# A change to a kernel

A Trainium2 kernel in raw Bass. Each change is traced through the code before it is run; then its result is given, and at the end why.

## The inputs

From the reference program:

~~~python
kernel_name = 'mk_lm_tower_d1_tok_ids1024_r4_bceca1'
~~~

The reference program's inputs, by name, type and shape:

~~~text
x: int32 [16, 256]
L0_tok_W: float32 [256, 50257]
L0_tok_b: float32 [256]
L0_attn_in_proj_weight: float32 [768, 256]
L0_attn_in_proj_bias: float32 [768]
L0_attn_out_proj_weight: float32 [256, 256]
L0_attn_out_proj_bias: float32 [256]
L0_ffn_W1: float32 [1024, 256]
L0_ffn_b1: float32 [1024]
L0_ffn_W2: float32 [256, 1024]
L0_ffn_b2: float32 [256]
~~~

## The kernel

This version passes the check below. Parts that the changes do not touch are left out, as marked.

~~~python
import numpy as np
import concourse.bass as bass
from concourse import mybir
from contextlib import ExitStack
F32 = mybir.dt.float32
F16 = mybir.dt.float16
BF16 = mybir.dt.bfloat16
I32 = mybir.dt.int32
ALU = mybir.AluOpType
ACT = mybir.ActivationFunctionType
X = mybir.AxisListType.X
P = 128
S, B, E = 16, 256, 256
NH, HD = 16, 16
FF = 4 * E
VOCAB = 50257
KT = E // P
T = 2
CT = T * P
TOK = S * B
NC = TOK // CT
G = P // 32
HQ = 4
HALVES = 2
NBLK = T * KT
BW = HQ * 32
SW = NBLK * BW
VW = HD + 1
NX = KT * G * HALVES
FB = FF // P
BT = 4
NB = TOK // (BT * P)
SCALE = HD ** -0.5
EPS = 1e-5
CTX_ONES = 2.0 ** 8
W_TOP = 2.0 ** 12
WARMUP = 28
FAR = -1e30
PIECE = 512
N_PIECES = 2 * KT * FF // PIECE
COL_BQ, COL_BK, COL_BV, COL_B1, COL_HEAD = 0, 2, 10, 12, 20
N_COLS = COL_HEAD + HQ
ROW_TOK, ROW_BO, ROW_B2 = 0, 1, 2
BANK_K = 2
BANK_Q = 3
BANK_UP = 4
BANK_FF = 6
ON_ACT = 4
W_ORDER = (1, 0, 2, 3)
BY_PE = 4
def build(nc, idx, table, rows, cols, wq, wk, wv, wo, w1, w2, ident, mask_l, mask_r, out):
    with ExitStack() as ctx:
        def sb(name, shape, dt=F32):
            return ctx.enter_context(nc.sbuf_tensor(name, shape, dt))
        def sem(name):
            return ctx.enter_context(nc.semaphore(name))
# ... lines 57 to 79 left out
        ones = sb("ones", [P, P])
# ... lines 81 to 116 left out
        ps = ctx.enter_context(nc.psum_tensor("ps", [P, 8, 512], F32))
# ... lines 118 to 128 left out
        vx_landed = [sem(f"vx_landed{i}") for i in range(2)]
        y_added = [sem(f"y_added{i}") for i in range(2)]
        y_stored = [sem(f"y_stored{i}") for i in range(2)]
        n2_landed = sem("n2_landed")
# ... lines 133 to 148 left out
        (n2t_done, n2t_hi, n2t_lo) = (sem(n) for n in ("n2t_done", "n2t_hi", "n2t_lo"))
        (k_done, q_done, v_done, kx_ready, kx_first, qs_ready, vs_ready) = (
            sem(n) for n in ("k_done", "q_done", "v_done", "kx_ready", "kx_first", "qs_ready", "vs_ready"))
        (scores_done, max_done, shift_done, exp_done, probt_ready, ctx_done, inv_done, ctxn_ready, ctxt_ready,
         ctxhi_ready, ctxlo_ready, attn_done, h1_ready) = (
            sem(n) for n in ("scores_done", "max_done", "shift_done", "exp_done", "probt_ready", "ctx_done", "inv_done",
                             "ctxn_ready", "ctxt_ready", "ctxhi_ready", "ctxlo_ready", "attn_done", "h1_ready"))
        (up_done, gelu_done, hi_cast, hi_copied, lo_done, down_done, y_ready) = (
            sem(n) for n in ("up_done", "gelu_done", "hi_cast", "hi_copied", "lo_done", "down_done", "y_ready"))
        def live(c):
            return 0 <= c < NC
        def tile(c, t):
            return slice((c * T + t) * E, (c * T + t + 1) * E)
        def chunk(c):
            return slice(c * T * E, (c + 1) * T * E)
        def landings1(c):
            return 32 * len(range(BY_PE + (c - BY_PE) % 3, c + 1, 3))
        def ring(c):
            return (c % 4) * CT
        def up_block(s):
            return (s - 3) // 2 if s >= 3 and s % 2 == 1 else None
        def down_block(s):
            return (s - 4) // 2 if s >= 4 and s % 2 == 0 else None
        def bank_out(c):
            return BANK_FF + 1 if c < 3 else BANK_Q
        def bank_v(c):
            return BANK_UP + 1 if c == 0 else BANK_Q
        def bank_turned(c):
            return BANK_FF + 1 if c == 1 else BANK_FF
        def bank_k(c, g):
            return 1 if c == 0 and g == 1 else BANK_K
        def rank(i):
            return W_ORDER.index(i)
        LAST = NB - 1
        def cast_on_dve(m):
            return 2 if m == LAST - 1 else ON_ACT
        def casts_ahead(m):
            return sum(cast_on_dve(i) for i in range(m))
        block = ctx.enter_context(nc.Block())
        @block.sync
        def _(sp):
            def prefill(c):
                sp.dma_start(hid[:, chunk(c)], rows[:, ROW_TOK, :]).then_inc(prefilled[c], 16)
            sp.dma_start(idx_sb[:], idx).then_inc(idx_landed, 16)
            prefill(0)
            sp.dma_start(w4[:, 1], wk).then_inc(w_landed[1], 16)
            sp.dma_start(w4[:, 2], wv).then_inc(w_landed[2], 16)
            prefill(1)
            prefill(2)
            sp.dma_start(bo_sb[:], rows[:, ROW_BO, 0:E]).then_inc(bo_landed, 16)
            sp.wait_ge(gathered[0], 16 * T)
            sp.wait_ge(gathered[1], 16 * T)
            prefill(3)
            def n1_turned(c):
                sp.wait_ge(n1lo_ready, c - BY_PE + 1)
                sp.wait_ge(v_done, c - 2)
                for t in range(T):
                    sp.dma_start_transpose(n1_t[:, c % 3, :, t * P:(t + 1) * P],
                                           n1_parts[:, c % 2, t].rearrange("p l e -> p (l e)"))\
                        .then_inc(n1_landed[c % 3], 16)
            def n2_turned(c):
                sp.wait_ge(n2lo_ready, c - 1)
                if c >= 4:
                    sp.wait_ge(up_done, FB * (c // 2 - 1))
                for t in range(T):
                    at = ring(c) + t * P
                    sp.dma_start_transpose(n2_t[:, :, at:at + P], n2_parts[:, t].rearrange("p l e -> p (l e)"))\
                        .then_inc(n2_landed, 16)
            def values_placed(c):
                sp.wait_ge(vs_ready, c + 1)
                if c >= 2:
                    sp.wait_ge(ctx_done, c - 1)
                else:
                    sp.wait_ge(v_ones_ready, 1)
                    sp.wait_ge(v_cleared, 1)
                for g in range(G):
                    rows32 = slice(32 * g, 32 * g + 32)
                    sp.dma_start(v_x[rows32, c % 2, :, g].rearrange("p t h x -> p t (h x)"),
                                 v_sb[rows32, c % 2].rearrange("p t h x -> p t (h x)")).then_inc(vx_landed[c % 2], 16)
            out_v = out.rearrange("(c t p) e -> c p t e", t=T, p=P)
            def store(m, p):
                c = 2 * m + p
                if m < LAST - 1:
                    sp.wait_ge(y_added[p], 16 * (m + 1))
                    sp.dma_start(out_v[c], hid[:, chunk(c)].rearrange("p (t e) -> p t e", t=T))\
                        .then_inc(y_stored[p], 16)
                    return
                sp.wait_ge(y_ready, c + 1)
                sp.dma_start(out_v[c], y[:, p]).then_inc(y_stored[p], 16)
            sp.wait_ge(gathered[2], 16 * T)
            values_placed(0)
            prefill(4)
            sp.dma_start(w12[:, 0, :], w1).then_inc(wff_landed[0], 16)
            prefill(5)
            for s in range(NC):
                if down_block(s - 1) is not None:
                    store(down_block(s - 1), 0)
                    store(down_block(s - 1), 1)
                if live(s + 1):
                    values_placed(s + 1)
                if s == 0:
                    sp.dma_start(w12[:, 1, :], w2).then_inc(wff_landed[1], 16)
                    prefill(6)
                if live(s + 7):
                    prefill(s + 7)
                if s >= 3:
                    n2_turned(s - 1)
                if BY_PE <= s + 3 < NC:
                    n1_turned(s + 3)
            n2_turned(NC - 1)
            for p in range(2):
                store(LAST - 1, p)
            for t in range(BT):
                sp.wait_ge(y_ready, 2 * LAST + t + 1)
                sp.dma_start(out_v[2 * LAST + t // T, :, t % T, :], y[:, t // T, t % T, :])\
                    .then_inc(y_stored[t // T], 16)
            for p in range(2):
                sp.wait_ge(y_stored[p], 16 * (LAST + T))
        @block.gpsimd
        def _(pool):
            def gather(c, ts=range(T)):
                if ts[0] == 0:
# ... lines 271 to 291 left out
            def add_output_bias(c):
                pool.wait_ge(n1_ready, c + 1)
                if c == 0:
                    pool.wait_ge(bo_ready, 1)
                nc.gpsimd.dma_start(hid[:, chunk(c)], bo_all[:], accum_op=ALU.add).then_inc(bo_added[c % 4], 16)
            def add_down_bias(c):
                pool.wait_ge(n2_ready, c + 1)
                nc.gpsimd.dma_start(hid[:, chunk(c)], rows[:, ROW_B2, :], accum_op=ALU.add)\
                    .then_inc(b2_added[c % 4], 16)
            def low_part1(c):
                pool.wait_ge(n1hi_ready, c - BY_PE + 1)
                nc.gpsimd.tensor_tensor(n1_parts[:, c % 2, :, 1, :], n1[:], n1_parts[:, c % 2, :, 0, :], ALU.subtract)\
                    .then_inc(n1lo_ready, 1)
            def add_down(m, p):
                c = 2 * m + p
                pool.wait_ge(y_ready, c + 1)
                pool.wait_ge(b2_added[c % 4], 16 * (c // 4 + 1))
                nc.gpsimd.dma_start(hid[:, chunk(c)], y[:, p].rearrange("p t e -> p (t e)"), accum_op=ALU.add)\
                    .then_inc(y_added[p], 16)
# ... lines 311 to 361 left out
        def _(dve):
            def statistics1(c):
                dve.wait_ge(gathered[c], 16 * T)
                for t in range(T):
                    last = nc.vector.bn_stats(stats1[:, c % 2, t, :], hid[:, tile(c, t)])
                last.then_inc(stats1_done, 1)
            def aggregate1(c):
                dve.wait_ge(stats1_done, c + 1)
                for t in range(T):
                    last = nc.vector.bn_aggr(mom1[:, c % 2, t, :], stats1[:, c % 2, t, :])
                last.then_inc(moments1, 1)
            def normalise1(c):
                dve.wait_ge(rstd1_ready, c + 1)
                if 1 <= c <= BY_PE:
                    dve.wait_ge(n1t_done, c)
                if c > BY_PE:
                    dve.wait_ge(n1lo_ready, c - BY_PE)
                for t in range(T):
                    last = nc.vector.tensor_scalar(n1[:, t, :], hid[:, tile(c, t)], mom1[:, c % 2, t, 0:1],
                                                   rstd1[:, c % 2, t:t + 1], ALU.subtract, ALU.mult)
                last.then_inc(n1_ready, 1)
            def low_turned1(c):
                dve.wait_ge(n1t_hi, c + 1)
                nc.vector.tensor_tensor(n1_t[:, c % 3, KT:2 * KT, :],
                                        ps[:, bank_turned(c), :].rearrange("p (k n) -> p k n", k=KT),
                                        n1_t[:, c % 3, 0:KT, :], ALU.subtract).then_inc(n1t_lo, 1)
            def low_part1(c):
                dve.wait_ge(n1hi_ready, c - BY_PE + 1)
                nc.vector.tensor_tensor(n1_parts[:, c % 2, :, 1, :], n1[:], n1_parts[:, c % 2, :, 0, :], ALU.subtract)\
                    .then_inc(n1lo_ready, 1)
            def residual(c):
                dve.wait_ge(bo_added[c % 4], 16 * (c // 4 + 1))
                dve.wait_ge(attn_done, c + 1)
                nc.vector.scalar_tensor_tensor(hid[:, chunk(c)], ps[:, bank_out(c), :], o_down[:], hid[:, chunk(c)],
                                               ALU.mult, ALU.add).then_inc(h1_ready, 1)
            def statistics2(c):
                dve.wait_ge(h1_ready, c + 1)
                for t in range(T):
                    last = nc.vector.bn_stats(stats2[:, t, :], hid[:, tile(c, t)])
                last.then_inc(stats2_done, 1)
            def aggregate2(c):
                dve.wait_ge(stats2_done, c + 1)
                for t in range(T):
                    last = nc.vector.bn_aggr(mom2[:, t, :], stats2[:, t, :])
                last.then_inc(moments2, 1)
            def normalise2(c):
                dve.wait_ge(rstd2_ready, c + 1)
                if 1 <= c <= 2:
                    dve.wait_ge(n2t_done, c)
                if c >= 3:
                    dve.wait_ge(n2hi_ready, c - 2)
                for t in range(T):
                    last = nc.vector.tensor_scalar(n2[:, t, :], hid[:, tile(c, t)], mom2[:, t, 0:1],
                                                   rstd2[:, t:t + 1], ALU.subtract, ALU.mult)
                last.then_inc(n2_ready, 1)
            def low_part2(c):
                dve.wait_ge(n2hi_ready, c - 1)
                nc.vector.tensor_tensor(n2_parts[:, :, 1, :], n2[:], n2_parts[:, :, 0, :], ALU.subtract)\
                    .then_inc(n2lo_ready, 1)
            def low_turned2(c):
                dve.wait_ge(n2t_hi, c + 1)
                nc.vector.tensor_tensor(n2_t[:, KT:2 * KT, ring(c):ring(c) + CT],
                                        ps[:, BANK_FF, :].rearrange("p (k n) -> p k n", k=KT),
                                        n2_t[:, 0:KT, ring(c):ring(c) + CT], ALU.subtract).then_inc(n2t_lo, 1)
            def softmax_top(c):
                dve.wait_ge(scores_done, c + 1)
                by_head = ps_scores.rearrange("p r (h k) -> p r h k", k=32)
                nc.vector.tensor_reduce(row_max[:], by_head, X, ALU.max).then_inc(max_done, 1)
                dve.wait_ge(max_done, c + 1)
                if c >= 1:
                    dve.wait_ge(exp_done, c)
                nc.vector.tensor_tensor(shifted[:].rearrange("p r (h k) -> p r h k", k=32), by_head,
                                        row_max[:].unsqueeze(3).to_broadcast([P, HALVES, SW // 32, 32]), ALU.subtract)\
                    .then_inc(shift_done, 1)
            def turn_probs(c):
                dve.wait_ge(exp_done, c + 1)
                nc.vector.transpose(prob_t[:].rearrange("p r n -> p (r n)"), prob[:].rearrange("p r n -> p (r n)"))\
                    .then_inc(probt_ready, 1)
# ... lines 440 to 454 left out
            def low_context(c):
                dve.wait_ge(ctxhi_ready, c + 1)
                if c >= 1:
                    dve.wait_ge(attn_done, c)
                nc.vector.tensor_tensor(ctx_lo[:], ctx_t[:], ctx_hi[:], ALU.subtract).then_inc(ctxlo_ready, 1)
            def ternary(j):
                w, at = j * PIECE // (KT * FF), j * PIECE % (KT * FF)
                part = t12[:, w, at:at + PIECE]
                if at == 0:
                    dve.wait_ge(sign_ready, w + 1)
                nc.vector.scalar_tensor_tensor(part, sizes[:, w, at:at + PIECE], limit[:, w:w + 1], part,
                                               ALU.is_gt, ALU.mult).then_inc(tern_ready, 1)
            def weight_scale():
                for i in (0, 1, 2, 3):
                    dve.wait_ge(w_landed[i], 16)
                    nc.vector.tensor_reduce(w_max[:, i:i + 1], w4[:, i].rearrange("p k n -> p (k n)"), X, ALU.max,
                                            apply_absolute_value=True).then_inc(w_maxima, 1)
                dve.wait_ge(w_maxima, 4)
                nc.vector.tensor_reduce(w_max[:, 4:5], w_max[:, 0:4], X, ALU.max).then_inc(w_max_ready, 1)
# ... lines 474 to 476 left out
            def weight_powers():
                dve.wait_ge(w_all, 1)
                nc.vector.tensor_reduce(w_pow2[:], ps[:, BANK_FF, 0:P], X, ALU.max).then_inc(w_pow2_ready, 1)
                dve.wait_ge(w_pow2_ready, 1)
                nc.vector.tensor_scalar(w_pow2[:], w_pow2[:], 1e-30, None, ALU.max).then_inc(w_pow2_ready, 1)
# ... lines 482 to 492 left out
            def low_weight(i):
                dve.wait_ge(w_up_ready, 1)
                dve.wait_ge(w_hi_ready, rank(i) + 1)
                nc.vector.scalar_tensor_tensor(w_lo[:, i], w4[:, i], w_up[:], w_hi[:, i], ALU.mult, ALU.subtract)\
                    .then_inc(w_lo_ready, 1)
            def output_bias():
                dve.wait_ge(bo_landed, 16)
                dve.wait_ge(bvo_done, 1)
                nc.vector.tensor_tensor(bo_all[:].rearrange("p (t e) -> p t e", t=T),
                                        ps[:, BANK_UP, 0:E].unsqueeze(1).to_broadcast([P, T, E]),
                                        bo_sb[:].unsqueeze(1).to_broadcast([P, T, E]), ALU.add)\
                    .then_inc(bo_ready, 1)
            def limits():
                dve.wait_ge(abs_total, 1)
# ... lines 507 to 510 left out
                dve.wait_ge(limit_ready, 2)
            def parts(m, f):
                n = m * FB + f + 1
                if f < cast_on_dve(m):
                    dve.wait_ge(gelu_done, n)
                    if m >= 1:
                        dve.wait_ge(down_done, 2 * m)
                    if m == 0 and f == 0:
                        dve.wait_ge(tern_ready, N_PIECES)
                        dve.wait_ge(w_lo_ready, 4)
                        dve.wait_ge(bvo_done, 1)
                    nc.vector.tensor_copy(act_hi[:, f, :], act[:, f, :]).then_inc(hi_cast, 1)
                    dve.wait_ge(hi_cast, casts_ahead(m) + f + 1)
                else:
                    dve.wait_ge(hi_copied, m * FB - casts_ahead(m) + f - cast_on_dve(m) + 1)
                nc.vector.tensor_tensor(act_lo[:, f, :], act[:, f, :], act_hi[:, f, :], ALU.subtract)\
                    .then_inc(lo_done, 1)
            def finish(m, p):
                c = 2 * m + p
                dve.wait_ge(down_done, c + 1)
                dve.wait_ge(b2_added[c % 4], 16 * (c // 4 + 1))
                dve.wait_ge(y_added[p], 16 * m)
                nc.vector.tensor_tensor(y[:, p], ps[:, BANK_UP + T * p:BANK_UP + T * p + T, 0:E],
                                        hid[:, chunk(c)].rearrange("p (t e) -> p t e", t=T), ALU.add).then_inc(y_ready, 1)
# ... lines 535 to 542 left out
            def first_keys():
# ... lines 544 to 548 left out
                last.then_inc(kx_first, 1)
            nc.vector.memset(ones[:], 1.0).then_inc(ones_ready, 1)
            nc.vector.memset(v_sb[:, :, :, :, HD:VW], CTX_ONES).then_inc(v_ones_ready, 1)
            dve.wait_ge(ones_ready, 1)
# ... lines 553 to 602 left out
            aggregate1(5)
            low_turned2(0)
            softmax_top(2)
            residual(1)
# ... lines 607 to 613 left out
            low_context(2)
            normalise2(1)
            normalise1(5)
            aggregate1(6)
            low_turned2(1)
            limits()
            for j in range(N_PIECES // 2):
                ternary(j)
            for s in range(3, NC):
                m, n = up_block(s), down_block(s)
                softmax_top(s)
                if s == 3:
                    residual(s - 1)
                    ternary(4)
                elif n is not None:
                    parts(n, 3)
                    normalise2(s - 1)
                    if live(s + 3):
                        normalise1(s + 3)
                else:
                    normalise2(s - 1)
                turn_probs(s)
                if s == 3:
                    statistics2(s - 1)
                    aggregate2(s - 1)
                    low_part1(5)
                    ternary(5)
                elif n is not None:
                    parts(n, 4)
                    parts(n, 5)
                else:
                    if live(s + 3):
                        normalise1(s + 3)
                scale_context(s)
                turn_context(s)
                if n is not None:
                    parts(n, 6)
                elif s >= 4 and live(s + 4):
                    statistics1(s + 4)
                elif s == 3:
                    ternary(6)
                low_context(s)
                if s == 3:
                    ternary(7)
                    normalise2(s - 1)
                    normalise1(s + 3)
                    parts(m, 0)
                    low_part2(s - 1)
                    statistics1(s + 4)
                elif n is not None:
                    parts(n, 7)
                    low_part2(s - 1)
                    if live(s + 4):
                        statistics1(s + 4)
                else:
                    if live(s + 4):
                        aggregate1(s + 4)
                    parts(m, 0)
                    low_part2(s - 1)
                    parts(m, 1)
                    if s == NC - 1:
                        parts(m, 2)
                residual(s)
                statistics2(s)
                aggregate2(s)
                if s == 3:
                    parts(m, 1)
                if m is not None and s < NC - 1:
                    parts(m, 2)
                if live(s + 4) and (s == 3 or n is not None):
                    aggregate1(s + 4)
            parts(LAST - 1, 3)
            parts(LAST - 1, 4)
            normalise2(NC - 1)
            parts(LAST - 1, 5)
            low_part2(NC - 1)
            parts(LAST - 1, 6)
            parts(LAST - 1, 7)
            finish(LAST - 1, 0)
            finish(LAST - 1, 1)
            for f in range(FB):
                parts(LAST, f)
            for t in range(BT):
                finish_last(t)
        @block.scalar
        def _(act_e):
            act_e.dma_start(w4[:, 0], wq).then_inc(w_landed[0], 16)
            act_e.dma_start(w4[:, 3], wo).then_inc(w_landed[3], 16)
            act_e.dma_start(cols_sb[:], cols).then_inc(cols_landed, 16)
            act_e.dma_start(id_sb[:], ident).then_inc(const_landed, 16)
            act_e.dma_start(ml_sb[:], mask_l).then_inc(const_landed, 16)
            act_e.dma_start(mr_sb[:], mask_r).then_inc(const_landed, 16)
            act_e.wait_ge(ones_ready, 1)
            nc.scalar.activation(warm[:], ones[:, 0:1], ACT.Exp)
            nc.scalar.memzero(v_x[:]).then_inc(v_cleared, 1)
            def high_weight(i):
                act_e.wait_ge(w_up_ready, 1)
                nc.scalar.activation(w_hi[:, i], w4[:, i], ACT.Copy, scale=w_up[:]).then_inc(w_hi_ready, 1)
            def high_part1(c):
                act_e.wait_ge(n1_ready, c + 1)
                if c >= BY_PE + 2:
                    act_e.wait_ge(n1_landed[(c - 2) % 3], landings1(c - 2))
                nc.scalar.activation(n1_parts[:, c % 2, :, 0, :], n1[:], ACT.Copy).then_inc(n1hi_ready, 1)
            def high_part2(c):
                act_e.wait_ge(n2_ready, c + 1)
                if c >= 3:
                    act_e.wait_ge(n2_landed, 32 * (c - 2))
                nc.scalar.activation(n2_parts[:, :, 0, :], n2[:], ACT.Copy).then_inc(n2hi_ready, 1)
            def exponentials(c):
                act_e.wait_ge(shift_done, c + 1)
                if c >= 1:
                    act_e.wait_ge(probt_ready, c)
                nc.scalar.activation(prob[:], shifted[:], ACT.Exp, scale=SCALE).then_inc(exp_done, 1)
            def queries(c):
                act_e.wait_ge(q_done, c + 1)
                if c >= 2:
                    act_e.wait_ge(scores_done, c - 1)
                for g in range(KT):
                    last = nc.scalar.activation(q_t[:, c % 2, g, :], ps[:, BANK_Q, g * CT:(g + 1) * CT], ACT.Identity,
                                                bias=cols_sb[:, COL_BQ + g:COL_BQ + g + 1], scale=w_down[:])
                last.then_inc(qs_ready, 1)
            def keys(c, g):
                if g == 0:
                    act_e.wait_ge(k_done, c + 1)
                    if c == 0:
                        act_e.wait_ge(k_down_ready, 1)
                    if c >= 2:
                        act_e.wait_ge(scores_done, c - 1)
                for h in range(HQ):
                    col = COL_BK + g * HQ + h
                    last = nc.scalar.activation(k_x[:, c % 2, g, h, :], ps[:, BANK_K, g * CT:(g + 1) * CT],
                                                ACT.Identity, bias=cols_sb[:, col:col + 1], scale=k_down[:, h:h + 1])
                if g == KT - 1 or c == 0:
                    last.then_inc(kx_ready, 1)
            def values(c):
                act_e.wait_ge(v_done, c + 1)
                if c >= 2:
                    act_e.wait_ge(vx_landed[c % 2], 64 * (c // 2))
                nc.scalar.activation(v_sb[:, c % 2, :, :, 0:HD].rearrange("p t h d -> p (t h) d"),
                                     ps[:, bank_v(c), :].rearrange("p (n d) -> p n d", d=HD), ACT.Copy)\
                    .then_inc(vs_ready, 1)
            def high_context(c):
                act_e.wait_ge(ctxt_ready, c + 1)
                if c >= 1:
                    act_e.wait_ge(attn_done, c)
                nc.scalar.activation(ctx_hi[:], ctx_t[:], ACT.Copy).then_inc(ctxhi_ready, 1)
            def up_bank(m, f):
                return f % 4 if m == LAST else BANK_UP + f % 4
            def gelu(m, f):
                n = m * FB + f + 1
                act_e.wait_ge(up_done, n)
                if m == 0 and f == 4:
                    act_e.wait_ge(tern_ready, N_PIECES)
                if m >= 1:
                    act_e.wait_ge(lo_done, n - FB)
                nc.scalar.activation(act[:, f, :], ps[:, up_bank(m, f), :], ACT.Gelu,
                                     bias=cols_sb[:, COL_B1 + f:COL_B1 + f + 1]).then_inc(gelu_done, 1)
            def high_part(m, f):
                act_e.wait_ge(gelu_done, m * FB + f + 1)
                if m >= 1:
                    act_e.wait_ge(down_done, 2 * m)
                nc.scalar.activation(act_hi[:, f, :], act[:, f, :], ACT.Copy).then_inc(hi_copied, 1)
            def down_copied(m, p):
                act_e.wait_ge(down_done, 2 * m + p + 1)
                if m >= 1:
                    act_e.wait_ge(y_added[p], 16 * m)
                nc.scalar.activation(y[:, p], ps[:, BANK_UP + T * p:BANK_UP + T * p + T, 0:E], ACT.Copy)\
                    .then_inc(y_ready, 1)
            def high_turned2(c):
                act_e.wait_ge(n2t_done, c + 1)
                nc.scalar.activation(n2_t[:, 0:KT, ring(c):ring(c) + CT],
                                     ps[:, BANK_FF, :].rearrange("p (k n) -> p k n", k=KT), ACT.Copy)\
                    .then_inc(n2t_hi, 1)
            def magnitudes(w):
                act_e.wait_ge(wff_landed[w], 16)
                nc.scalar.activation(sizes[:, w, :], w12[:, w, :], ACT.Abs, accum_out=abs_sum[:, w:w + 1])\
                    .then_inc(abs_ready, 1)
            def signs(w):
                nc.scalar.activation(t12[:, w, :], w12[:, w, :], ACT.Sign).then_inc(sign_ready, 1)
            def high_turned1(c):
                act_e.wait_ge(n1t_done, c + 1)
                nc.scalar.activation(n1_t[:, c % 3, 0:KT, :], ps[:, bank_turned(c), :].rearrange("p (k n) -> p k n", k=KT),
                                     ACT.Copy).then_inc(n1t_hi, 1)
            high_weight(1)
            high_weight(0)
            high_weight(2)
            high_weight(3)
            high_turned1(0)
            keys(0, 0)
            queries(0)
            values(0)
            high_turned1(1)
            for s in range(NC):
                m, n = up_block(s), down_block(s)
                if m is None and n is None:
                    exponentials(s)
                    if s + 2 < BY_PE:
                        high_turned1(s + 2)
                    keys(s + 1, 0)
                    queries(s + 1)
                    keys(s + 1, 1)
                    high_context(s)
                    values(s + 1)
                    if s == 1:
                        magnitudes(0)
                    if s >= 1:
                        high_turned2(s - 1)
                    if s == 2:
                        signs(0)
                    if s >= 1:
                        high_part1(s + 3)
                    if s == 1:
                        magnitudes(1)
                elif n is not None:
                    if live(s + 1):
                        queries(s + 1)
                    exponentials(s)
                    for f in range(ON_ACT, FB):
                        high_part(n, f)
                    high_part2(s - 1)
                    if live(s + 1):
                        values(s + 1)
                        keys(s + 1, 0)
                    high_context(s)
                    if live(s + 1):
                        keys(s + 1, 1)
                    if live(s + 3):
                        high_part1(s + 3)
                else:
                    if down_block(s - 1) is not None:
                        down_copied(down_block(s - 1), 0)
                        down_copied(down_block(s - 1), 1)
                    if live(s + 1):
                        queries(s + 1)
                    if s == 3:
                        signs(1)
                    exponentials(s)
                    if live(s + 1):
                        keys(s + 1, 0)
                        values(s + 1)
                    gelu(m, 0)
                    if s == NC - 1:
                        high_part2(s - 1)
                    gelu(m, 1)
                    if s == NC - 1:
                        gelu(m, 2)
                        gelu(m, 3)
                    high_context(s)
                    if 3 < s < NC - 1:
                        high_part2(s - 1)
                    if s < NC - 1:
                        gelu(m, 2)
                        gelu(m, 3)
                    if live(s + 1):
                        keys(s + 1, 1)
                    if s == 3:
                        high_part2(s - 1)
                    if live(s + 3):
                        high_part1(s + 3)
                    for f in range(4, FB):
                        if s == NC - 1 and f == FB - 1:
                            high_part(m, 2)
                            high_part(m, 3)
                        gelu(m, f)
                    if live(s + 1):
                        nc.scalar.activation(warm[:], ones[:, 0:1], ACT.Exp)
            for f in range(ON_ACT, FB - 1):
                high_part(LAST - 1, f)
            high_part2(NC - 1)
            high_part(LAST - 1, FB - 1)
            for f in range(FB):
                gelu(LAST, f)
                if f >= ON_ACT:
                    high_part(LAST, f)
        @block.tensor
        def _(pe):
            def mm(o, l, r, start, stop):
                return nc.tensor.matmul(o, l, r, start=start, stop=stop)
            def scores(c):
                par = c % 2
                pe.wait_ge(kx_ready, c + 1)
# ... lines 895 to 899 left out
                for r in range(HALVES):
                    mm(ps[:, r, 0:SW], ml_bf[64 * r:64 * r + 64, :], mr_bf[64 * r:64 * r + 64, :], True, False)
                for t in range(T):
                    for k in range(KT):
                        j = t * KT + k
                        for g in range(G):
                            at = slice(t * P + 32 * g, t * P + 32 * g + 32)
                            for r in range(HALVES):
                                rows64 = slice(64 * r, 64 * r + 64)
                                last = mm(ps[32 * g:32 * g + 32, r, j * BW:(j + 1) * BW]
                                          .rearrange("p (h n) -> p h n", h=HQ),
                                          q_t[rows64, par, k, at], k_x[rows64, par, k, :, at],
# ... lines 912 to 921 left out
            def turned_rows(c):
                if c < BY_PE:
                    pe.wait_ge(n1t_lo, c + 1)
                else:
                    pe.wait_ge(n1_landed[c % 3], landings1(c))
            def queries(c):
                turned_rows(c)
                if c == 0:
                    pe.wait_ge(w_lo_ready, rank(0) + 1)
                if c >= 2:
                    pe.wait_ge(vs_ready, c)
                if c >= 5:
                    pe.wait_ge(h1_ready, c - 1)
                project(c, 0, (BANK_Q, BANK_Q)).then_inc(q_done, 1)
            def keys(c):
                turned_rows(c)
                if c == 0:
                    pe.wait_ge(w_lo_ready, rank(1) + 1)
                else:
                    pe.wait_ge(kx_ready, c)
                project(c, 1, (BANK_K, bank_k(c, 1))).then_inc(k_done, 1)
            def values(c):
                if c == 0:
                    pe.wait_ge(w_lo_ready, rank(2) + 1)
                else:
                    pe.wait_ge(qs_ready, c + 1)
                for t in range(T):
                    for n, (w, x) in enumerate(part_pairs):
                        for k in range(KT):
                            last = mm(ps[:, bank_v(c), t * E:(t + 1) * E], n1_t[:, c % 3, x * KT + k, t * P:(t + 1) * P],
                                      w[:, 2, k, :], n + k == 0, n + k == len(part_pairs) - 1 + KT - 1)
                last.then_inc(v_done, 1)
            def contexts(c):
                par = c % 2
                pe.wait_ge(vx_landed[par], 64 * (c // 2 + 1))
                pe.wait_ge(probt_ready, c + 1)
                for t in range(T):
                    for k in range(KT):
                        for r in range(HALVES):
                            for h in range(HQ):
                                at = ((t * KT + k) * HQ + h) * 32
                                last = mm(ps_places[32 * h:32 * h + 32, t, k, :, r, :], prob_t[:, r, at:at + 32],
                                          v_x[:, par, t, :, (k * HALVES + r) * HQ + h, :], True, True)
                last.then_inc(ctx_done, 1)
            def attn_out(c):
                pe.wait_ge(ctxhi_ready, c + 1)
                pe.wait_ge(ctxlo_ready, c + 1)
                if c == 0:
                    pe.wait_ge(w_lo_ready, rank(3) + 1)
                    pe.wait_ge(bo_ready, 1)
                elif c < 3:
                    pe.wait_ge(h1_ready, c)
                elif live(c + 1):
                    pe.wait_ge(vs_ready, c + 2)
                for t in range(T):
                    for n, (w, x) in enumerate(((w_hi, ctx_hi), (w_hi, ctx_lo), (w_lo, ctx_hi))):
                        for k in range(KT):
                            last = mm(ps[:, bank_out(c), t * E:(t + 1) * E], x[:, t, k, :], w[:, 3, k, :],
                                      n + k == 0, n + k == 2 + KT - 1)
                last.then_inc(attn_done, 1)
            def up(m, f):
                n = m * FB + f + 1
                first = ring(2 * m)
                if f == 0:
                    if m >= 1:
                        pe.wait_ge(n2_landed, 32 * 2 * m)
                    if m == 0:
                        pe.wait_ge(n2t_lo, 2)
                        pe.wait_ge(tern_ready, N_PIECES // 2)
                        pe.wait_ge(limit_ready, 1)
                if m == 0 and f == 3:
                    pe.wait_ge(h1_ready, 3)
                if f >= 4:
                    pe.wait_ge(gelu_done, n - 4)
                elif 1 <= m < LAST:
                    pe.wait_ge(y_ready, 2 * (m - 1) + f // T + 1)
                bank = f % 4 if m == LAST else BANK_UP + f % 4
                for i in range(2 * KT):
                    k = i % KT
                    last = mm(ps[:, bank, :], t12[:, 0, k * FF + f * P:k * FF + (f + 1) * P],
                              n2_t[:, i, first:first + BT * P], i == 0, i == 2 * KT - 1)
                last.then_inc(up_done, 1)
            def down_part(m, ts, fs):
                for t in ts:
                    if fs[0] == 0:
                        if m == 0 and t == 0:
                            pe.wait_ge(tern_ready, N_PIECES)
                        if m < LAST:
                            pe.wait_ge(gelu_done, FB * m + 5 + t)
                        else:
                            pe.wait_ge(y_ready, 2 * LAST - 1 + t // T)
                    for f in fs:
                        if t == 0:
                            pe.wait_ge(lo_done, m * FB + f + 1)
                        for i, part in enumerate((act_hi, act_lo)):
                            last = mm(ps[:, BANK_UP + t, 0:E], part[:, f, t * P:(t + 1) * P],
                                      t12[:, 1, f * E:(f + 1) * E], f + i == 0, f == FB - 1 and i == 1)
                    if fs[-1] == FB - 1 and (m == LAST or t % T == T - 1):
                        last.then_inc(down_done, 1)
            pe.wait_ge(ones_ready, 1)
            def idle(count):
                for _ in range(count):
                    mm(ps[:, BANK_FF + 1, 0:P], ones[:], ones[:], True, True)
            idle(WARMUP)
            pe.wait_ge(const_landed, 48)
            pe.wait_ge(w_spread_ready, 1)
            mm(ps[:, BANK_FF, 0:P], w_spread[:], id_sb[:], True, True).then_inc(w_all, 1)
            pe.wait_ge(bv_rep_ready, 1)
            for k in range(KT):
                last = mm(ps[:, BANK_UP, 0:E], bv_rep[:, k, :], w4[:, 3, k, :], k == 0, k == KT - 1)
            last.then_inc(bvo_done, 1)
            def turn_second(c):
                pe.wait_ge(n2_ready, c + 1)
                if c == 0:
                    pe.wait_ge(n1t_lo, BY_PE)
                else:
                    pe.wait_ge(n2t_lo, c)
                for k in range(KT):
                    for t in range(T):
                        last = nc.tensor.transpose(ps[:, BANK_FF, k * CT + t * P:k * CT + (t + 1) * P],
                                                   n2[:, t, k * P:(k + 1) * P], id_sb[:])
                last.then_inc(n2t_done, 1)
            def turn_first(c):
                pe.wait_ge(n1_ready, c + 1)
                pe.wait_ge(w_up_ready, 1)
                if c >= 2:
                    pe.wait_ge(n1t_lo, c)
                for k in range(KT):
                    for t in range(T):
                        last = nc.tensor.transpose(ps[:, bank_turned(c), k * CT + t * P:k * CT + (t + 1) * P],
                                                   n1[:, t, k * P:(k + 1) * P], id_sb[:])
                last.then_inc(n1t_done, 1)
            idle(18)
            turn_first(0)
            idle(5)
            keys(0)
            queries(0)
            values(0)
            turn_first(1)
            pe.wait_ge(masks_ready, 1)
            for s in range(NC):
                m, n = up_block(s), down_block(s)
                scores(s)
                if 2 <= s <= 3:
                    turn_second(s - 2)
                if 1 <= s <= 3:
                    attn_out(s - 1)
                if m is None and n is None:
                    keys(s + 1)
                    queries(s + 1)
                    if s == 2:
                        pe.wait_ge(abs_ready, 2)
                        pe.wait_ge(vs_ready, 1)
                        mm(ps[:, BANK_UP + 1, 0:2], ones[:], abs_sum[:], True, True).then_inc(abs_total, 1)
                    if s + 2 < BY_PE:
                        turn_first(s + 2)
                    contexts(s)
                    values(s + 1)
                elif m is not None:
                    if live(s + 1):
                        queries(s + 1)
                        keys(s + 1)
                        values(s + 1)
                    ahead = (1, 5) if live(s + 1) else (4, 7)
                    for f in range(ahead[0]):
                        up(m, f)
                    contexts(s)
                    for f in range(ahead[0], ahead[1]):
                        up(m, f)
                    attn_out(s)
                    for f in range(ahead[1], FB):
                        up(m, f)
                else:
                    queries(s + 1)
                    keys(s + 1)
                    values(s + 1)
                    down_part(n, range(BT), range(0, 2))
                    contexts(s)
                    down_part(n, range(BT), range(2, 6))
                    attn_out(s)
                    down_part(n, range(BT), range(6, FB))
            down_part(LAST - 1, range(BT), range(0, 4))
            down_part(LAST - 1, range(BT), range(4, FB))
            for f in range(FB):
                up(LAST, f)
            pe.wait_ge(h1_ready, NC)
            down_part(LAST, range(BT), range(0, 5))
            down_part(LAST, range(BT), range(5, FB))
def kernel(x, L0_tok_W, L0_tok_b, L0_attn_in_proj_weight, L0_attn_in_proj_bias, L0_attn_out_proj_weight,
           L0_attn_out_proj_bias, L0_ffn_W1, L0_ffn_b1, L0_ffn_W2, L0_ffn_b2):
    import concourse.bacc as bacc
    from concourse.bass_utils import run_bass_kernel_spmd
    arr = np.asarray
    cont = np.ascontiguousarray
    def contract(w):
        w = arr(w)
        return cont(w.reshape(w.shape[0] // P, P, w.shape[1]).transpose(1, 0, 2))
    def by_partition(v):
        return cont(arr(v).reshape(-1, P).T)
    idx = cont(arr(x).T.reshape(NC * T, P).T)
    w_in = arr(L0_attn_in_proj_weight).reshape(NH, 3, HD, E)
    b_in = arr(L0_attn_in_proj_bias).reshape(NH, 3, HD)
    w_v = w_in[:, 2].reshape(E, E)
    b_v = b_in[:, 2].reshape(KT, HALVES, HQ, HD).transpose(0, 2, 1, 3)
    w_o = arr(L0_attn_out_proj_weight).reshape(E, KT, HALVES, HQ, HD).transpose(0, 1, 3, 2, 4).reshape(E, E)
    head = (np.arange(P)[:, None] // HD % HQ == np.arange(HQ)[None, :]).astype(np.float32)
    b_k = np.where(head[:, None, :] > 0, by_partition(b_in[:, 1])[:, :, None], 0.0).reshape(P, KT * HQ)
    cols = cont(np.concatenate([by_partition(b_in[:, 0]), b_k, by_partition(b_v), by_partition(L0_ffn_b1), head],
                               axis=1).astype(np.float32))
    rows = cont(np.broadcast_to(np.stack([np.concatenate([arr(b), arr(b)]) for b in
                                          (L0_tok_b, L0_attn_out_proj_bias, L0_ffn_b2)]), (P, 3, T * E)))
    entry = np.arange(P) % 32 // S
    key_entry = np.arange(SW) // S % 2
    mask_l = np.zeros((P, P), np.float32)
    mask_r = np.zeros((P, SW), np.float32)
    for r in range(HALVES):
        for e in range(2):
            mask_l[64 * r + e] = entry == e
            mask_r[64 * r + e] = np.where(key_entry == e, 0.0, FAR)
    arrays = {
        "idx": idx,
        "table": cont(arr(L0_tok_W).T),
        "rows": rows,
        "cols": cols,
        "wq": contract(w_in[:, 0].reshape(E, E).T),
        "wk": contract(w_in[:, 1].reshape(E, E).T),
        "wv": contract(w_v.T),
        "wo": contract(w_o.T),
        "w1": contract(arr(L0_ffn_W1).T).reshape(P, KT * FF),
        "w2": contract(arr(L0_ffn_W2).T).reshape(P, FB * E),
        "ident": np.eye(P, dtype=np.float32),
        "mask_l": mask_l,
        "mask_r": mask_r,
    }
    nc = bacc.Bacc("TRN2", target_bir_lowering=False, num_devices=1)
    aps = [nc.dram_tensor(f"in_{n}", a.shape, mybir.dt.from_np(a.dtype), kind="ExternalInput").ap()
           for n, a in arrays.items()]
    out = nc.dram_tensor("out", (TOK, E), F32, kind="ExternalOutput").ap()
    build(nc, *aps, out)
    r = run_bass_kernel_spmd(nc, [{f"in_{n}": a for n, a in arrays.items()}], core_ids=[0])
    return cont(r.results[0]["out"].reshape(B, S, E).transpose(1, 0, 2))
~~~

## The check

Each version is built for the chip and then run in the instruction-level simulator with its race detector on. The run must end, and the outputs must be finite and agree with the reference within bounds. A version can fail by a data race, a semaphore race, a deadlock, NaN or inf, wrong values, a read of memory that it has not written, or a refusal by the build. The simulator fills memory that was never written with NaN and refuses most reads of bytes that still belong to an earlier tile.

## Change 1, to the kernel above

~~~diff
--- before.py
+++ after.py
@@ -175,6 +175,10 @@
             return BANK_UP + 1 if c == 0 else BANK_Q
         def bank_turned(c):
             return BANK_FF + 1 if c == 1 else BANK_FF
+        def turn2(c):
+            return 2 if c == NC - 1 else c
+        def bank_turned2(c):
+            return BANK_K if c == NC - 1 else BANK_FF
         def bank_k(c, g):
             return 1 if c == 0 and g == 1 else BANK_K
         def rank(i):
@@ -247,15 +251,15 @@
                 if live(s + 1):
                     values_placed(s + 1)
                 if s == 0:
+                    prefill(6)
+                    sp.wait_ge(vx_landed[1], 64)
                     sp.dma_start(w12[:, 1, :], w2).then_inc(wff_landed[1], 16)
-                    prefill(6)
                 if live(s + 7):
                     prefill(s + 7)
                 if s >= 3:
                     n2_turned(s - 1)
                 if BY_PE <= s + 3 < NC:
                     n1_turned(s + 3)
-            n2_turned(NC - 1)
             for p in range(2):
                 store(LAST - 1, p)
             for t in range(BT):
@@ -419,9 +423,9 @@
                 nc.vector.tensor_tensor(n2_parts[:, :, 1, :], n2[:], n2_parts[:, :, 0, :], ALU.subtract)\
                     .then_inc(n2lo_ready, 1)
             def low_turned2(c):
-                dve.wait_ge(n2t_hi, c + 1)
+                dve.wait_ge(n2t_hi, turn2(c) + 1)
                 nc.vector.tensor_tensor(n2_t[:, KT:2 * KT, ring(c):ring(c) + CT],
-                                        ps[:, BANK_FF, :].rearrange("p (k n) -> p k n", k=KT),
+                                        ps[:, bank_turned2(c), :].rearrange("p (k n) -> p k n", k=KT),
                                         n2_t[:, 0:KT, ring(c):ring(c) + CT], ALU.subtract).then_inc(n2t_lo, 1)
             def softmax_top(c):
                 dve.wait_ge(scores_done, c + 1)
@@ -627,9 +631,6 @@
                     ternary(4)
                 elif n is not None:
                     parts(n, 3)
-                    normalise2(s - 1)
-                    if live(s + 3):
-                        normalise1(s + 3)
                 else:
                     normalise2(s - 1)
                 turn_probs(s)
@@ -661,10 +662,13 @@
                     low_part2(s - 1)
                     statistics1(s + 4)
                 elif n is not None:
+                    normalise2(s - 1)
                     parts(n, 7)
-                    low_part2(s - 1)
+                    if live(s + 3):
+                        normalise1(s + 3)
                     if live(s + 4):
                         statistics1(s + 4)
+                    low_part2(s - 1)
                 else:
                     if live(s + 4):
                         aggregate1(s + 4)
@@ -673,6 +677,7 @@
                     parts(m, 1)
                     if s == NC - 1:
                         parts(m, 2)
+                        parts(m, 3)
                 residual(s)
                 statistics2(s)
                 aggregate2(s)
@@ -682,12 +687,11 @@
                     parts(m, 2)
                 if live(s + 4) and (s == 3 or n is not None):
                     aggregate1(s + 4)
-            parts(LAST - 1, 3)
             parts(LAST - 1, 4)
             normalise2(NC - 1)
             parts(LAST - 1, 5)
-            low_part2(NC - 1)
             parts(LAST - 1, 6)
+            low_turned2(NC - 1)
             parts(LAST - 1, 7)
             finish(LAST - 1, 0)
             finish(LAST - 1, 1)
@@ -780,9 +784,11 @@
                 nc.scalar.activation(y[:, p], ps[:, BANK_UP + T * p:BANK_UP + T * p + T, 0:E], ACT.Copy)\
                     .then_inc(y_ready, 1)
             def high_turned2(c):
-                act_e.wait_ge(n2t_done, c + 1)
+                act_e.wait_ge(n2t_done, turn2(c) + 1)
+                if c == NC - 1:
+                    act_e.wait_ge(up_done, FB * (c // 2 - 1))
                 nc.scalar.activation(n2_t[:, 0:KT, ring(c):ring(c) + CT],
-                                     ps[:, BANK_FF, :].rearrange("p (k n) -> p k n", k=KT), ACT.Copy)\
+                                     ps[:, bank_turned2(c), :].rearrange("p (k n) -> p k n", k=KT), ACT.Copy)\
                     .then_inc(n2t_hi, 1)
             def magnitudes(w):
                 act_e.wait_ge(wff_landed[w], 16)
@@ -830,13 +836,13 @@
                     exponentials(s)
                     for f in range(ON_ACT, FB):
                         high_part(n, f)
-                    high_part2(s - 1)
                     if live(s + 1):
                         values(s + 1)
                         keys(s + 1, 0)
                     high_context(s)
                     if live(s + 1):
                         keys(s + 1, 1)
+                    high_part2(s - 1)
                     if live(s + 3):
                         high_part1(s + 3)
                 else:
@@ -848,20 +854,24 @@
                     if s == 3:
                         signs(1)
                     exponentials(s)
-                    if live(s + 1):
+                    if live(s + 1) and s > 3:
                         keys(s + 1, 0)
                         values(s + 1)
                     gelu(m, 0)
                     if s == NC - 1:
                         high_part2(s - 1)
                     gelu(m, 1)
-                    if s == NC - 1:
+                    if s == 3:
+                        values(s + 1)
+                    if s in (3, NC - 1):
                         gelu(m, 2)
                         gelu(m, 3)
                     high_context(s)
+                    if s == 3:
+                        keys(s + 1, 0)
                     if 3 < s < NC - 1:
                         high_part2(s - 1)
-                    if s < NC - 1:
+                    if 3 < s < NC - 1:
                         gelu(m, 2)
                         gelu(m, 3)
                     if live(s + 1):
@@ -879,7 +889,7 @@
                         nc.scalar.activation(warm[:], ones[:, 0:1], ACT.Exp)
             for f in range(ON_ACT, FB - 1):
                 high_part(LAST - 1, f)
-            high_part2(NC - 1)
+            high_turned2(NC - 1)
             high_part(LAST - 1, FB - 1)
             for f in range(FB):
                 gelu(LAST, f)
@@ -983,7 +993,10 @@
                 n = m * FB + f + 1
                 first = ring(2 * m)
                 if f == 0:
-                    if m >= 1:
+                    if m == LAST:
+                        pe.wait_ge(n2t_lo, 3)
+                        pe.wait_ge(n2_landed, 32 * (2 * m - 1))
+                    elif m >= 1:
                         pe.wait_ge(n2_landed, 32 * 2 * m)
                     if m == 0:
                         pe.wait_ge(n2t_lo, 2)
@@ -1019,9 +1032,9 @@
                     if fs[-1] == FB - 1 and (m == LAST or t % T == T - 1):
                         last.then_inc(down_done, 1)
             pe.wait_ge(ones_ready, 1)
-            def idle(count):
+            def idle(count, bank=BANK_FF + 1):
                 for _ in range(count):
-                    mm(ps[:, BANK_FF + 1, 0:P], ones[:], ones[:], True, True)
+                    mm(ps[:, bank, 0:P], ones[:], ones[:], True, True)
             idle(WARMUP)
             pe.wait_ge(const_landed, 48)
             pe.wait_ge(w_spread_ready, 1)
@@ -1034,11 +1047,11 @@
                 pe.wait_ge(n2_ready, c + 1)
                 if c == 0:
                     pe.wait_ge(n1t_lo, BY_PE)
-                else:
+                elif c == 1:
                     pe.wait_ge(n2t_lo, c)
                 for k in range(KT):
                     for t in range(T):
-                        last = nc.tensor.transpose(ps[:, BANK_FF, k * CT + t * P:k * CT + (t + 1) * P],
+                        last = nc.tensor.transpose(ps[:, bank_turned2(c), k * CT + t * P:k * CT + (t + 1) * P],
                                                    n2[:, t, k * P:(k + 1) * P], id_sb[:])
                 last.then_inc(n2t_done, 1)
             def turn_first(c):
@@ -1075,6 +1088,9 @@
                         mm(ps[:, BANK_UP + 1, 0:2], ones[:], abs_sum[:], True, True).then_inc(abs_total, 1)
                     if s + 2 < BY_PE:
                         turn_first(s + 2)
+                    if s == 0:
+                        pe.wait_ge(bo_ready, 1)
+                    idle((4, 4, 9)[s], BANK_UP)
                     contexts(s)
                     values(s + 1)
                 elif m is not None:
@@ -1082,7 +1098,7 @@
                         queries(s + 1)
                         keys(s + 1)
                         values(s + 1)
-                    ahead = (1, 5) if live(s + 1) else (4, 7)
+                    ahead = (4, 7) if s == 3 else (1, 5) if live(s + 1) else (4, 8)
                     for f in range(ahead[0]):
                         up(m, f)
                     contexts(s)
@@ -1101,12 +1117,15 @@
                     attn_out(s)
                     down_part(n, range(BT), range(6, FB))
             down_part(LAST - 1, range(BT), range(0, 4))
-            down_part(LAST - 1, range(BT), range(4, FB))
+            down_part(LAST - 1, range(BT), range(4, 5))
+            turn_second(NC - 1)
+            down_part(LAST - 1, range(BT), range(5, FB))
             for f in range(FB):
                 up(LAST, f)
             pe.wait_ge(h1_ready, NC)
             down_part(LAST, range(BT), range(0, 5))
-            down_part(LAST, range(BT), range(5, FB))
+            down_part(LAST, range(BT), range(5, FB - 1))
+            down_part(LAST, range(BT), range(FB - 1, FB))
 def kernel(x, L0_tok_W, L0_tok_b, L0_attn_in_proj_weight, L0_attn_in_proj_bias, L0_attn_out_proj_weight,
            L0_attn_out_proj_bias, L0_ffn_W1, L0_ffn_b1, L0_ffn_W2, L0_ffn_b2):
     import concourse.bacc as bacc
~~~

### Trace

1. Hunks in order, with NC=16, NB=8, LAST=7, FB=8, N_PIECES=8.
- Helpers `turn2` and `bank_turned2` map chunk 15 to count index 2 and bank 2.
- SP: `prefill(6)` comes first, then a wait on `vx_landed[1]` 64, then the w2 load. `n2_turned(15)` is gone.
- DVE: `low_turned2` is generalised. On even steps `normalise2(s-1)`, `normalise1(s+3)` and `low_part2(s-1)` move. `parts(6,3)` moves into step 15. `low_part2(15)` becomes `low_turned2(15)`.
- ACT: `high_turned2` gains an `up_done` wait for chunk 15. On even steps `high_part2` moves later. Step 3 is reordered. `high_part2(15)` becomes `high_turned2(15)`.
- PE: `up(7,0)` has new waits, and `idle` takes a bank. `turn_second` takes a bank and waits less. `idle((4,4,9)[s], BANK_UP)` follows a `bo_ready` wait. `ahead` changes at steps 3 and 15. `turn_second(15)` sits inside the down part of block 6, and the last down part is split.

2. SP at s=0. `values_placed(1)` has just issued G=4 DMAs of 16 each on `vx_landed[1]`, so 64 is the exact full count. The next increments come from `values_placed(3)`, issued by SP later. They cannot meet this wait. `values_placed(1)` needs `vs_ready` 2 from ACT step 0. w2 is first needed by `magnitudes(1)` in ACT step 1. No cycle arises among these.

3. Counts for chunk 15. `n2t_done`, `n2t_hi` and `n2t_lo` each rise for chunks 0, 1 and 15. `turn2(15)+1` is 3, and `pe.wait_ge(n2t_lo, 3)` matches. `n2_turned` runs for chunks 2 to 14, which is 13 chunks of 32. `n2_landed` 32*(14-1)=416 is the full total, so every half of chunk 14 has landed. Removing `n2_turned(15)` leaves no printed wait above 13 chunks: `high_part2(14)` asks for 12.

4. Does `turn_second(15)` overwrite live data in bank 2? The last writer there is PE `keys(15)`, read by ACT `keys(15, g)`. `scores(15)` waits `kx_ready` 16 before that point in PE order, so those reads are complete. The next user is `up(7,2)`, since `f % 4` is 2. It follows `up(7,0)`, which waited for `n2t_lo` 3, and that increment comes from the DVE read, itself after the ACT read. Both collision and overwrite are excluded. The open down accumulations are in banks 4 to 7, so the transposes clear no has-written bits of theirs; the Trainium skill's PSUM page limits the clearing to the bank written.

5. Source n2. `normalise2(15)` waits `n2hi_ready` 13, which is `high_part2(14)`. `low_part2(14)` precedes it on DVE. PE waits `n2_ready` 16. Dropping the `n2t_lo` wait for c=15 leaves nothing to guard, because the bank is different.

6. Destination `n2_t` at ring(15)=768. Its former content is chunk 11, used by up block 5. ACT waits `up_done` 8*(7-1)=48, the end of block 5. `up(5,0)` had waited `n2_landed` 320, which covers chunk 11's DMA. The chunk 14 DMA writes columns 512 to 767, which are disjoint. `low_turned2` follows `n2t_hi`. Ordered.

7. Tail cycle? PE: down part f 0 to 3, then 4, then `turn_second(15)`. DVE: `parts(6,3)` in step 15, then `parts(6,4)`, `normalise2(15)`, parts 5 and 6, `low_turned2(15)`, part 7. ACT: high parts 4, 5, 6, `high_turned2(15)`, high part 7. From DVE, PE needs only lo parts up to 4 and `n2_ready`, both before anything on DVE that waits on PE's transpose. The chain ends.

8. Step 15. `parts(6,3)` waits `hi_copied` 48-24+3-2+1=26, given by `high_part(6,3)`, which ACT runs before `gelu(6,7)` and after `gelu(6,6)`. That needs `up(6,6)`. PE with (4, 8) runs ups 4 to 7 after `contexts(15)` and before `attn_out(15)`. `up(6,7)` wants `gelu_done` of f=3, available before `high_context(15)`. `attn_out(15)` wants `ctxlo_ready` 16, which precedes the parts on DVE. `residual(15)` then follows. No loop. The `act_lo` reuse is guarded by `down_done` 12 inside `high_part`.

9. Even step, s=8. DVE reaches `normalise2(7)` after `low_context(8)`; its wait `n2hi_ready` 5 was met by ACT step 7. ACT `high_part2(7)` follows `keys(9,1)` and waits `n2_ready` 8, then `high_part1(11)` waits `n1_ready` 12. DVE `normalise1(11)` precedes `low_part2(7)`, which waits `n2hi_ready` 6. `parts(3,7)` needs high part 7, early on ACT. SP `n2_turned(7)` then lets `up(3,0)` of step 9 start. `mom2` is rewritten by `aggregate2(8)` after `normalise2(7)`, and `mom1` parity is untouched by the moved statistics. Part of Pool's order is unprinted, but the relative order of `n2_ready` and `n1_ready` is unchanged.

10. Step 3, where ups 1 to 3 now run before `contexts(3)`. Can `up(0,1)` hit bank 5 while `limits` still reads it? `up(0,0)` waits `tern_ready` 4; `ternary(0..3)` follow `limits()`, which ends with `dve.wait_ge(limit_ready, 2)`. Closed. `up(0,2)` in bank 6 is after `n2t_lo` 2. `up(0,3)` in bank 7 waits `h1_ready` 3, and `residual(2)` runs on DVE directly after `softmax_top(3)`, with `attn_out(2)` already issued.

11. ACT at step 3: `queries(4)`, `signs(1)`, `exponentials(3)`, gelus 0 and 1, `values(4)`, gelus 2 and 3, `high_context(3)`, keys. PE `values(4)` needs only `qs_ready` 5, so the ups are reached. `contexts(3)` needs `probt_ready` 4, supplied from `exponentials(3)`. `attn_out(3)` waits `vs_ready` 5, which comes before `high_context(3)`. `up(0,7)` needs gelu 3. `gelu(0,4)` waits `tern_ready` 8, after DVE's `low_context(3)`, whose input is already given. If act shares bytes with sizes, the first four gelus still follow the four ternaries through `up_done`.

12. Idle matmuls in bank 4 at s=0, 1, 2. The bank's last content is the bvo product, read by `output_bias`, and `pe.wait_ge(bo_ready, 1)` orders that read. `up(0,0)` later starts with start true. Contexts cannot live in bank 4, since on even steps they run amid down accumulations there. Could the wait deadlock? It blocks `contexts(0)`, and the DVE position of `output_bias()` is in left-out lines. Its inputs, `bo_landed` and `bvo_done`, are issued early. Only a placement after `scale_context(0)` would form a cycle; no printed line shows that.

13. Splitting down parts. Start is set only at f+i==0 and the `down_done` increment only where `fs[-1] == FB - 1`, so `range(5, 7)` gives none and the last piece gives four. `lo_done` is awaited at t=0 of each piece. Counts hold.

14. Weighing: no fault follows from the printed lines. The riskiest new access is `turn_second(15)` into bank 2 with `high_turned2(15)` into the ring, closed by `scores(15)`'s `kx_ready` wait, by `up_done` 48 and by `n2t_lo` 3. The residual doubt is a deadlock from the earlier `bo_ready` wait or Pool's unseen order. The forecast is a pass.

Verdict before the run: it passes the check (chance of passing: 84 in 100).

### Result

The version passed the check. It also gave the right result on a Trainium2 chip.

## Why change 1 passed

A near version failed with a data race:

~~~text
PsumBankConflict: PSUM bank conflict (core 0): PE WRITE(ps) and the earlier DVE READ(ps) both use PSUM bank 7, partitions 0-31, and nothing orders them: the earlier instruction is DVE instruction #65 and engine PE is only synchronized with DVE instructions through #64.
[cut]
~~~

From that version to this one:

~~~diff
--- before.py
+++ after.py
@@ -1033,7 +1033,7 @@
                         last.then_inc(down_done, 1)
             pe.wait_ge(ones_ready, 1)
-            def idle(count):
+            def idle(count, bank=BANK_FF + 1):
                 for _ in range(count):
-                    mm(ps[:, BANK_FF + 1, 0:P], ones[:], ones[:], True, True)
+                    mm(ps[:, bank, 0:P], ones[:], ones[:], True, True)
             idle(WARMUP)
             pe.wait_ge(const_landed, 48)
@@ -1089,5 +1089,7 @@
                     if s + 2 < BY_PE:
                         turn_first(s + 2)
-                    idle((4, 4, 9)[s])
+                    if s == 0:
+                        pe.wait_ge(bo_ready, 1)
+                    idle((4, 4, 9)[s], BANK_UP)
                     contexts(s)
                     values(s + 1)
~~~

The riskiest spot is the filler `idle((4, 4, 9)[s], BANK_UP)` before `contexts(s)`. These matmuls write real PSUM, so their bank must have no pending reader.

The near version used bank 7, which is also `bank_out(c)` for `c < 3`. At s=1 PE issues `attn_out(0)` into bank 7 and then the filler. `residual(0)` on DVE reads that bank, and PE has no wait on its `h1_ready` before the filler: `pe.wait_ge(h1_ready, c)` in `attn_out(1)` comes only at s=2. The message says PE was ordered only through DVE #64 while #65 read bank 7. It does not name the line; #65 is likely `residual(0)`.

Here the filler writes bank 4. Its earlier product, from the matmuls that increment `bvo_done`, is read by `output_bias`, which increments `bo_ready`. The new `pe.wait_ge(bo_ready, 1)` at s=0 orders that read first. The older `bo_ready` wait in `attn_out(0)` comes only at s=1, too late for the first filler. `up(0, 0)` later reuses bank 4 on PE with start true.

The deciding rule is the Trainium skill's PSUM page: two engines on one bank and quadrant need ordering. The message applies it. The new wait alone, without the bank move, was not run.

The trace in hindsight. The forecast was right. Step 12 decided it: it placed the filler in bank 4, found `output_bias` as the reader and closed it with `pe.wait_ge(bo_ready, 1)`. It did not weigh why bank 7 was unsafe. Steps 4 and 6 closed the other large risk, chunk 15's transposes in bank 2.

Step 9 is false in "`parts(3,7)` needs high part 7": at s=8, `down_block(8)` is (8-4)//2 = 2, so the call is `parts(2,7)`.

Step 12 rested on left-out lines for where `output_bias()` is called, and steps 7 and 9 on Pool's unprinted order. The passing run settles the deadlock doubt for both.

To carry over. When filler matmuls are added or moved to another PSUM bank, list every pending read or write of that bank by another engine at each trip and find a wait, earlier in PE's order than the filler, that covers each engine's last such access; and see that no accumulation is open in that bank, since a filler with start true clears its has-written bits.
